# A change to a kernel

A Trainium2 kernel in raw Bass. Each change is traced through the code before it is run; then its result is given, and at the end why.

## The inputs

The reference program's inputs, by name, type and shape:

~~~text
x: float32 [16, 56, 128]
ctx_1024: float32 [16, 1500, 128]
mask_Bx1xSxS2_if1: int32 [16, 1, 56, 1500]
g_xattn: float32 [2]
g_ffn: float32 [2]
L0_xattn_Wv: float32 [8, 8]
L0_xattn_Wk: float32 [8, 8]
L0_xattn_Wq: float32 [8, 8]
L0_xattn_Wo: float32 [128, 128]
L0_xattn_bo: float32 [128]
L0_ffn_gate_w: float32 [128, 8]
L0_ffn_sh_gate: float32 [128, 256]
L0_ffn_sh_up: float32 [128, 256]
L0_ffn_sh_down: float32 [256, 128]
L0_ffn_rt_gate: float32 [8, 128, 256]
L0_ffn_rt_up: float32 [8, 128, 256]
L0_ffn_rt_down: float32 [8, 256, 128]
L1_xattn_Wq: float32 [1024, 128]
L1_xattn_bq: float32 [1024]
L1_xattn_Wkv: float32 [2048, 128]
L1_xattn_bkv: float32 [2048]
L1_xattn_Wo: float32 [128, 1024]
L1_xattn_bo: float32 [128]
L1_ffn_w_gate: float32 [512, 128]
L1_ffn_w_up: float32 [512, 128]
L1_ffn_w_down: float32 [128, 512]
~~~

## The kernel

This version passes the check below. Parts that the changes do not touch are left out, as marked.

~~~python
import concourse.bass as bass
from concourse import mybir
from contextlib import ExitStack
import math
import struct
F32 = mybir.dt.float32
F16 = mybir.dt.float16
BF16 = mybir.dt.bfloat16
I32 = mybir.dt.int32
ALU = mybir.AluOpType
ACT = mybir.ActivationFunctionType
AX = mybir.AxisListType
def wait(engine, semaphore, value):
    if not isinstance(value, int) or value > 0:
        engine.wait_ge(semaphore, value)
def flamingo_kernel(nc, x, ctx_in, mask, g_xattn, g_ffn,
                    wv0, wk0, wq0, wo0, bo0, gate_w, sh_gate, sh_up, sh_down, rt_gate, rt_up, rt_down,
                    wq1, bq1, wkv1, bkv1, wo1, bo1, w_gate, w_up, w_down, out):
    B, S, E = x.shape
    S2 = ctx_in.shape[1]
    H = 16
    D0 = E // H
# ... lines 23 to 27 left out
    TT = NTOK // 128
    HALF = NTOK // 2
    G = 4
    HG = H // G
# ... lines 32 to 39 left out
    T1 = ROWS // 128
# ... lines 41 to 48 left out
    SCALE0 = float(E) ** -0.5
# ... lines 50 to 54 left out
    EARLY = (B - 2) * S // 128
    ctx = ExitStack()
    with ctx:
# ... lines 58 to 60 left out
        def sem(name):
            if name not in sems:
                sems[name] = ctx.enter_context(nc.semaphore(name))
            return sems[name]
        ident = sb("ident", [128, 128])
# ... lines 66 to 69 left out
        place = sb("place", [128, HG, 32])
# ... lines 71 to 76 left out
        x_tok = sb("x_tok", [128, TT, E])
        x_norm = sb("x_norm", [128, TT, E])
# ... lines 79 to 114 left out
        c_in = [sb(f"c_in{p}", [KP, KC, E]) for p in range(2)]
# ... lines 116 to 118 left out
        row_inv = sb("row_inv", [128, 2, T1])
# ... lines 120 to 144 left out
        out0_w = carve([128, 4, 128])
# ... lines 146 to 149 left out
        sum_3 = carve([KP, 3, E])
        sum_1 = carve([KP, E])
# ... lines 152 to 163 left out
        sum_6 = carve([KP, 6, E])
# ... lines 165 to 169 left out
        block_diag = carve([128, 3, E])
        wo0_sb = carve([128, E])
        wo0_t = carve([128, E])
# ... lines 173 to 190 left out
        c_split1 = carve([128, 2, KC, E], F16)
        c_keep1 = [carve([128, 2, KC, E], F16)[0:KP],
                   g_w[:].rearrange("p e i -> p (e i)")[0:KP, 0:KC * E].bitcast(F16)
                   .rearrange("p (n c e) -> p n c e", c=KC, n=2)]
        c_t1 = [carve([128, 2, KC, 128], F16) for _ in range(2)]
        GROUPS1 = [(0, 4), (4, T1)]
        before_p1 = at[0]
        p1 = [carve([128, 2, KC, 128 * (b - a)], F16) for a, b in GROUPS1]
# ... lines 199 to 205 left out
        silu0 = carve([128, 2, 512])
        act0 = carve([128, 2, 512])
        act_split = [carve([128, 2, 512], F16) for _ in range(3)]
        g_flat, u_flat = (w[:].rearrange("p e i -> p (e i)") for w in (g_w, u_w))
        words = 3 * JC * 128
        w_round = g_flat[:, 0:words].rearrange("p (n j h) -> p n j h", n=3, j=JC)
        tern_words = words // 2
        halves1 = [t.bitcast(F16).rearrange("p (n c k) -> p n c k", n=2, c=KC)
                   for t in (u_flat[:, tern_words:tern_words + KC * 128], wg_sb[:].rearrange("p n j h -> p (n j h)"))]
        w_tern, w_tern_t = (t.bitcast(BF16).rearrange("p (n j h) -> p n j h", n=3, j=JC)
                            for t in (g_flat[:, words:words + words // 2], u_flat[:, 0:words // 2]))
        at[0] = 0
        xq = carve([128, TT, E], BF16)
        xq_t = carve([128, TT, 128], BF16)
        hq = carve([128, 2, INNER1], BF16)
# ... lines 221 to 226 stand in the diff
        T_BANK = 6
        def score_banks1(par, t):
            first = 3 * ((t + par) % 2)
            return bank[:, first:first + 3, 0:4 * KP]
        def pair(u):
            return bank[:, 3 + 2 * (u % 2):5 + 2 * (u % 2), :]
        def pair_flat(u, dt=F32):
            t = pair(u).rearrange("p a b -> p (a b)")
            return t if dt is F32 else t.bitcast(dt)
        def pair_chunks(u, cols):
            return pair_flat(u)[0:KP, 0:UC * 128].rearrange("p (c n) -> p c n", n=128)[:, :, 0:cols]
        block = ctx.enter_context(nc.Block())
        RING0 = [("s", 0, 0), ("prep", 0), ("s", 0, 1), ("spread", 0), ("s", 0, 2), ("prep", 1), ("s", 0, 3), ("s", 0, 4),
                 ("s", 0, 5), ("neg", 0), ("s", 1, 0), ("s", 1, 1), ("spread", 1), ("s", 1, 2), ("s", 1, 3), ("s", 1, 4),
                 ("s", 1, 5), ("neg", 1)]
        def ring0(*what):
            return pair(RING0.index(what))
        def wait_ring0(pe, b, par, *what):
            k, at_b, at_par = RING0.index(what) - 2, b, par
            while True:
                if k < 0:
                    k, at_b, at_par = k + len(RING0), b - 1, 1 - par
                fixed = isinstance(at_b, int)
# ... lines 250 to 273 left out
        def wait_apart(engine, name, *waits):
            for semaphore, count in waits:
                wait(engine, semaphore, count)
            engine.sem_inc(sem(f"passed_{name}"), 1)
# ... lines 278 to 285 left out
        def per_use(b, par, n):
            if isinstance(b, int):
# ... lines 288 to 295 left out
        def early_turned(t):
            return bank[:, T_BANK, 128 * (t % 4):128 * (t % 4 + 1)]
# ... lines 298 to 300 left out
        assert EARLY == TT - 1
        def in_bank_7(t):
            return bank[:, 7, 128 * (t % 4):128 * (t % 4 + 1)]
        def load(engine, name, pairs):
            for dst, src in pairs:
                few = src.shape[-1] * src.shape[0] <= 1024 or len(src.shape) == 2 and src.shape[1] <= 8
                engine.dma_start(dst, src, allow_slow_non_contiguous=few).then_inc(sem(name), 16)
        def sync_load_context(sp, layer, b, par):
            if layer == 0:
                wait_apart(sp, "sp", (sem("low0"), b - 1))
                wait_apart(sp, "sp", (sem("c_sum0"), b - 1))
            else:
                wait_apart(sp, "sp", (sem("split_done1"), b - 1))
# ... lines 314 to 316 left out
            wait_apart(sp, "sp", (sem("mask_done"), b))
# ... lines 318 to 320 left out
            wait_apart(sp, "sp", (sem("st0"), (b - 1) * (2 * NP)))
            for g in range(G):
                if g % 2 == 0:
                    wait_apart(sp, "sp", (sem(f"ct_done0_{g // 2}"), b + 1))
                rows = 64 * (g % 2)
                sp.dma_start(c_stack[par][0:64, g], c_t0[rows:rows + 64, g // 2]).then_inc(sem(f"stack{par}_{g}"), 16)
                sp.dma_start(c_stack[par][64:96, g], c_t0[rows:rows + 32, g // 2]).then_inc(sem(f"stack{par}_{g}"), 16)
        def sync_keep(sp, b, par):
            wait_apart(sp, "sp", (sem("split_done1"), b + 1))
            wait_apart(sp, "sp", (sem("pv_done1"), 4 * (b - 1)))
            sp.dma_start(c_keep1[par], c_split1[0:KP]).then_inc(sem("kept1"), 16)
        def turned1(b, par, t):
            return sem(f"turned1_{(t + par) % 2}"), 56 * (b - par) + 16 * ((T1 * par + t) // 2 + 1)
        def sync_turn1(sp, b, par, t):
            grp = 0 if t < GROUPS1[1][0] else 1
            first = GROUPS1[grp][0]
            if t == first:
                wait_apart(sp, "sp", (sem("pv_done1"), 4 * (b - 1) + 2 * grp + 2))
            wait_apart(sp, "sp", (sem("low_done1"), b * T1 + t + 1))
            sp.dma_start_transpose(p1[grp][:, 1, :, 128 * (t - first):128 * (t - first + 1)],
                                   halves1[(t + par) % 2][:, 1].rearrange("p c k -> p (c k)"))\
# ... lines 342 to 350 stand in the diff
            wait_apart(sp, "sp", (sem("u_scaled1"), 2 * (b - 1) + grp + 1))
            sp.dma_start(x_norm_t[:, 128 * a:128 * z],
                         inverse_rows[par, 128 * a:128 * z].unsqueeze(0).broadcast_to((128, 128 * (z - a))))\
                .then_inc(sem("inverse1"), 16)
        def sync_turn_context1(sp, b, par):
            wait_apart(sp, "sp", (sem("split_done1"), b + 1))
            wait_apart(sp, "sp", (sem("scores1"), (b - 1) * T1))
            sp.dma_start_transpose(c_t1[par].rearrange("p n c k -> p (n c) k"), c_split1.rearrange("p n c e -> p (n c e)"))\
                .then_inc(sem("c_turned1"), 16)
        @block.sync
        def _(sp):
            load(sp, "in_x", [(x_tok[:], x.rearrange("b s e -> (b s) e").rearrange("(t p) e -> p t e", p=128))])
            for n, w in enumerate((wq0, wk0, wv0)):
                sp.dma_start(w8[:, n, :], w.unsqueeze(0).broadcast_to((H, D0, D0))).then_inc(sem("in_w8"), 16)
            load(sp, "in_w0", [(wo0_sb[:], wo0), (bo0_col[:], bo0.rearrange("(e o) -> e o", o=1))])
            sync_load_context(sp, 0, 0, 0)
            sync_load_mask(sp, 0)
            sync_load_context(sp, 0, 1, 1)
            def layer0(b, par, first, last):
# ... lines 370 to 377 left out
                else:
                    if not (isinstance(b, int) and b + 2 >= B):
                        sync_load_context(sp, 0, b + 2, par)
                    sync_stack(sp, b + 1, 1 - par)
                    if not (isinstance(b, int) and b + 2 >= B):
                        sync_load_mask(sp, b + 2)
            sync_stack(sp, 0, 0)
            sync_load_mask(sp, 1)
            batches(sp, layer0)
            sp.wait_ge(sem("c_sum0"), B)
            sync_load_context(sp, 1, 0, 0)
            sync_load_context(sp, 1, 1, 1)
            sp.wait_ge(sem("st0"), B * 2 * NP)
            load(sp, "in_down0", [
                (d_w[:, 0:NE].rearrange("p e c h -> p (e c) h"), rt_down.rearrange("e (c p) h -> p (e c) h", p=128)),
                (d_w[:, NE], sh_down.rearrange("(c p) h -> p c h", p=128))])
            sp.wait_ge(sem("w_tern"), 3)
            sync_keep(sp, 0, 0)
            def layer1(b, par, first, last):
                if not (isinstance(b, int) and b + 2 >= B):
                    sync_load_context(sp, 1, b + 2, par)
# ... lines 399 to 414 stand in the diff
                sp.dma_start(out.rearrange("b s e -> (b s) e")[128 * t:128 * (t + 1), :], x_tok[:, t, :])\
                    .then_inc(sem("stored"), 16)
            sp.wait_ge(sem("stored"), 16 * TT)
        def pool_rstd(pool, number, tiles_before, tiles):
            a, z = tiles
            pool.wait_ge(sem("ln_var"), tiles_before + z - a)
            pool.tensor_scalar(rstd[:, a:z], mean_var[:, a:z, 1], EPS, None, ALU.add).then_inc(sem("ln_eps"), 1)
            pool.wait_ge(sem("ln_eps"), number + 1)
            pool.tensor_tensor(rstd[:, a:z], rstd[:, a:z], half_neg[:, a:z], ALU.pow).then_inc(sem("ln_rstd"), 1)
        def pool_high1(pool, b, par, t):
            wait_apart(pool, "pool", (sem("exp_done1"), b * T1 + t + 1), (sem("turned_high1"), 2 * (b * T1 + t - 1)))
            pool.tensor_copy(halves1[(t + par) % 2][:, 0, :, 0:KP], e_row[(t + par) % 2][:].rearrange("p (c k) -> p c k", c=KC))\
                .then_inc(sem("high_done1"), 1)
        def pool_context1(pool, b, par):
            pool.wait_ge(sem("high1"), b + 1)
# ... lines 430 to 432 left out
        def _(pool):
            for m in (bq1_pad, ident, ident16, ident_b, expert_row, spread_w, row_of):
                pool.memset(m[:], 0.0).then_inc(sem("const_0"), 1)
            for m in (ones_f, head_of, place):
# ... lines 437 to 439 left out
            for m in (ident, ident16, ident_b):
# ... lines 441 to 444 left out
            pool.affine_select(out=place[:], in_=place[:], compare_op=ALU.is_ge, fill=0.0, base=0,
# ... lines 446 to 453 left out
            pool.affine_select(out=place[:], in_=place[:], compare_op=ALU.is_ge, fill=0.0, base=D0 - 1,
# ... lines 455 to 490 left out
            def divide0(b, par, h):
                pool.wait_ge(sem("inv0"), b * 2 + (h + 1))
                if par == 0 and h == 0 and not (isinstance(b, int) and b < 2):
# ... lines 494 to 500 left out
            def layer0(b, par, first, last):
                if not last:
                    mask0(b + 1, 1 - par)
                if not first:
                    divide0(b - 1, 1 - par, 0)
                if not (isinstance(b, int) and b + 2 >= B):
# ... lines 507 to 509 left out
                if not first:
# ... lines 511 to 513 left out
                if isinstance(b, int) and b < 2:
# ... lines 515 to 546 left out
            def layer1(b, par, first, last):
# ... lines 548 to 552 left out
            pool_rstd(pool, 4, 3 * TT, (0, EARLY))
            pool_rstd(pool, 5, 3 * TT + EARLY, (EARLY, TT))
        def pe_norm_t(pe, layer):
            pe.wait_ge(sem("ln_norm"), TT * (layer + 1))
            wait(pe, sem("const"), 1)
            for t in range(TT):
                pe.transpose(bank[:, t // 4, 128 * (t % 4):128 * (t % 4 + 1)], x_norm[:, t, :], ident[:])\
                    .then_inc(sem("ln_turned"), 1)
        def pe_block_turn(pe, ready, tiles, where, name="block_ready"):
            pe.wait_ge(sem(name), ready)
            for t in tiles:
                pe.transpose(where(t), block_t[:, 128 * t:128 * (t + 1)], ident[:]).then_inc(sem("block_turned"), 1)
        def pe_norm_half(pe, tiles):
            pe.wait_ge(sem("ln_norm"), TT * 2 + tiles[-1] + 1)
            for t in tiles:
                pe.transpose(in_bank_7(t), x_norm[:, t, :], ident[:]).then_inc(sem("ln_turned"), 1)
        def pe_rows0(pe, b, par, t):
            if t % 2 == 0:
                pe.wait_ge(sem(f"stack{par}_{t // 2}"), per_use(b, par, 32))
            wait(pe, sem("max_done0"), b * T0 + t)
# ... lines 573 to 576 left out
        def pe_neg0(pe, b, par, h, place):
            pe.wait_ge(sem("negc0"), b * 2 + (h + 1))
            for t in range(4):
                last = pe.matmul(place[:, 0, R0 * t:R0 * (t + 1)], negc[:, t:t + 1].broadcast_to((R0, 128)), ident16[0:R0, 0:R0],
                                 start=True, stop=True)
            if h == 0:
                last = pe.matmul(place[:, 1, 0:S], none_valid[:].broadcast_to((R0, 128)), ident16[0:R0, 0:S],
# ... lines 584 to 600 left out
        def pe_pv0(pe, b, par, h, i):
            if i == 0:
                wait(pe, sem("u_raw0"), b * 2 + h)
# ... lines 604 to 616 left out
        def pe_spread0(pe, b, h, place):
            pe.wait_ge(sem("u_raw0"), b * 2 + (h + 1))
            pe.matmul(place[:, 0, 0:R0], spread_w[:].rearrange("p a b -> p (a b)"), u_raw[h][:], start=True, stop=True)\
                .then_inc(sem("spread0"), 1)
        def pe_proj0(pe, b, place):
            pe.wait_ge(sem("u_done0"), b * 2)
            for n in range(4):
                last = pe.matmul(place[:, 1, 0:2 * S].rearrange("p (b s) -> p b s", b=2), out0_w[:, n, :],
                                 u0[:, :, n // 2, S * (n % 2):S * (n % 2 + 1)], start=(n == 0), stop=(n == 3))
            last.then_inc(sem("projected0"), 2)
        def pe_prep0(pe, b, n, place):
            pe.wait_ge(sem("low0"), b + 1)
            if isinstance(b, int) and b == 0 and n == 0:
                pe.wait_ge(sem("const"), 3)
            into = place.rearrange("p a b -> p (a b)").bitcast(F16)
# ... lines 632 to 641 left out
        def projected1():
            return bank[:, T_BANK, 0:2 * S]
        def turned_half1():
            return bank[:, T_BANK, :].bitcast(F16)[:, 0:UC * 128]
        def pe_turn1(pe, b, par, t, u, after_proj=False):
            if u == 0:
                pe.wait_ge(sem("high_done1"), b * T1 + t + 1)
            wait(pe, sem("high_copied1"), 2 * (b * T1 + t) + u)
            if after_proj:
                pe.wait_ge(sem("block_done1"), b)
            if isinstance(b, int) and b == B - 1 and t in (3, 4) and u == 0:
                pe.wait_ge(sem("residual"), 2 * TT + (4 if t == 3 else EARLY))
            for c in range(UC):
                last = pe.transpose(turned_half1()[:, 128 * c:128 * (c + 1)], halves1[(t + par) % 2][:, 0, UC * u + c, :],
                                    ident16[:])
            last.then_inc(sem("turned_high1"), 1)
        def pe_proj1(pe, b):
            pe.wait_ge(sem("u_scaled1"), b * 2)
            for h in range(H):
# ... lines 661 to 666 stand in the diff
                    pe.wait_ge(sem("ct_done1"), 2)
                else:
                    pe.wait_ge(sem("c_turned1"), b * 16)
            wait(pe, sem("exp_done1"), b * T1 + t - 1)
            for k in range(3):
                for ql, cl in ((0, 0), (0, 1), (1, 0)):
                    last = pe.matmul(score_banks1(par, t)[:, k, :], q1[:, ql, b, 128 * t:128 * (t + 1)],
                                     c_t1[par][:, cl, 4 * k:4 * k + 4, 0:KP],
                                     start=(ql == 0 and cl == 0), stop=(ql == 1))
            last.then_inc(sem("scores1"), 1)
        def pe_pv1(pe, b, par, grp, first, end):
            a, z = GROUPS1[grp]
            cols = 128 * (z - a)
            if first == 0:
                for t in (z - 2, z - 1):
                    pe.wait_ge(*turned1(b, par, t))
                pe.wait_ge(sem("high_copied1"), 2 * (b * T1 + z))
                wait(pe, sem("u_scaled1"), 2 * b + grp)
                if grp == 0:
                    pe.wait_ge(sem("kept1"), (b + 1) * 16)
            for c in range(first, end):
                for cl, pl in ((0, 0), (0, 1), (1, 0)):
                    last = pe.matmul(bank[:, U_BANK, 0:cols], c_keep1[par][:, cl, c, :], p1[grp][0:KP, pl, c, :],
                                     start=(c == 0 and cl + pl == 0), stop=(c == KC - 1 and cl == 1))
                if c in (UC - 1, KC - 1):
                    last.then_inc(sem("pv_done1"), 1)
        @block.tensor
        def _(pe):
# ... lines 695 to 703 stand in the diff
                h, half = n // 2, n % 2
                if n >= 3:
                    pe.wait_ge(sem("q0_low"), n - 2)
                pe.matmul(bank[0:96, n % 3, 0:HALF], a_heads[:, h].rearrange("p a b -> p (a b)"),
                          x_norm_t[:, HALF * half:HALF * (half + 1)], start=True, stop=True)\
                    .then_inc(sem("q0_made"), 1)
                if n == 8:
                    pe.wait_ge(sem("w0_place"), G + 4)
                    pe.wait_ge(sem("w0_sb"), 1)
# ... lines 713 to 721 stand in the diff
            pe.wait_ge(sem("const_set"), 4)
            for t in range(4):
                pe_rows0(pe, 0, 0, t)
            pe.wait_ge(sem("ct_done0_0"), 1)
            pe_neg0(pe, 0, 0, 0, pair(0))
            pe_rows0(pe, 0, 0, 4)
            def layer0(b, par, first, last):
                for h in range(2):
                    before = (b, par, 0) if h == 1 else (b - 1, 1 - par, 1)
                    after = (b, par, 1) if h == 0 else (b + 1, 1 - par, 0)
                    has_before, has_after = h == 1 or not first, h == 0 or not last
                    for i in range(NP):
                        if has_before:
                            pe_pv0(pe, *before, i)
                        if i in (1, 4) and has_after:
# ... lines 737 to 741 left out
                        if i == 1 and not first:
                            wait_ring0(pe, b, par, "spread", h)
                            pe_spread0(pe, b - 1, h, ring0("spread", h))
                            if h == 0 and par == 1 and not (isinstance(b, int) and b < 3):
# ... lines 746 to 768 left out
            for n in range(8):
                last = pe.transpose(bank[:, 3 + n // 4, 128 * (n % 4):128 * (n % 4 + 1)], wo1_sb[:, n, :], ident[:])
# ... lines 771 to 782 left out
            pe.wait_ge(sem("residual"), TT)
# ... lines 784 to 796 left out
            for t in range(TT):
                last = pe.transpose(bank[0:NE, t // 4, 128 * (t % 4):128 * (t % 4 + 1)], one_hot[:, t, :], ident[:])
# ... lines 799 to 801 left out
            for t in range(TT):
                last = pe.transpose(in_banks_56(t), x_norm[:, t, :], ident[:])
            last.then_inc(sem("xs_turned"), 1)
            def hot_rows(n):
                half, e = n // (NE + 1), n % (NE + 1)
                if e < NE:
                    a, z = FFN_HALVES[half]
                    r = half * NE + e
                    wait(pe, sem("hot_mask"), r)
# ... lines 811 to 837 left out
            for m in range(UNITS0):
# ... lines 839 to 850 left out
                wait(pe, sem("act0"), m - 1)
# ... lines 852 to 890 left out
            pe.wait_ge(sem("q1_low"), 2 * H)
            pe_scores1(pe, 0, 0, 0)
            def layer1(b, par, first, last):
                for t in range(T1):
                    if t < T1 - 1:
                        pe_scores1(pe, b, par, t + 1)
                    elif not last:
                        pe_scores1(pe, b + 1, 1 - par, 0)
                    turn = (b, par, t - 1) if t > 0 else (b - 1, 1 - par, T1 - 1)
                    has_turn = not (first and t == 0)
                    proj = t == T1 - 1 and par == 0 and not first
                    if t >= 5:
                        product = (b, par, 0, 3 * (t - 5), 3 * (t - 4))
                    elif t < 2:
                        product = (b - 1, 1 - par, 0, 3 * (t + 2), 3 * (t + 3))
# ... lines 906 to 912 stand in the diff
                    elif has_turn:
                        pe_turn1(pe, *turn, 0)
                    if has_product:
                        pe_pv1(pe, *product[:4], middle)
                    if has_turn:
                        pe_turn1(pe, *turn, 0 if proj else 1, proj)
                    if has_product and middle < product[4]:
                        pe_pv1(pe, *product[:3], middle, product[4])
                    if proj:
                        pe_turn1(pe, *turn, 1)
                    if last and t in (3, 4):
                        pe.wait_ge(sem("high_copied1"), 2 * (b * T1 + t))
# ... lines 925 to 930 stand in the diff
            def up1(t):
                wait(pe, sem("act1"), t - 1)
                for n in range(2):
                    pe.matmul(bank[:, 2 * (t % 2) + n, :], xq_t[:, t, :],
                              w_tern_t[:, n].rearrange("p a b -> p (a b)"), start=True, stop=True)\
                        .then_inc(sem("up1"), 1)
            def down1(t):
                pe.wait_ge(sem("hq"), t + 1)
                into = bank[:, 4 + t % 2, :].bitcast(BF16)
                for j in range(JC):
                    last = pe.transpose(into[:, 128 * j:128 * (j + 1)], hq[:, t % 2, 128 * j:128 * (j + 1)], ident_b[:])
                if t == LATE_AT:
                    pe.wait_ge(sem("xq"), 2)
                    last = pe.transpose(into[:, 512:640], xq[:, TT - 1, :], ident_b[:])
                last.then_inc(sem("hq_turned"), 1)
                pe.wait_ge(sem("hq_t"), t + 1)
                wait(pe, sem("final"), t - 1)
                if t == 1:
                    pe.wait_ge(sem("residual"), 3 * TT)
# ... lines 950 to 954 left out
            for t in range(EARLY):
# ... lines 956 to 959 left out
            for t in range(TT):
                if t + 1 < TT:
                    if t + 1 == EARLY:
# ... lines 963 to 966 left out
                if t == 1:
                    pe_block_turn(pe, 4, range(EARLY, TT), late_turned)
                down1(t)
        def act_norm_t(act, layer):
            for n in range(2):
                act.wait_ge(sem("ln_turned"), TT * layer + (4 if n == 0 else TT))
                cols = 512 if n == 0 else NTOK - 512
                act.copy(x_norm_t[:, 512 * n:512 * n + cols], bank[:, n, 0:cols]).then_inc(sem("ln_t"), 1)
# ... lines 975 to 978 left out
        def act_u0(act, b, par, h):
            act.wait_ge(sem("pv_done0"), b * 2 + (h + 1))
            if not (isinstance(b, int) and b == 0):
                act.wait_ge(sem("spread0"), b * 2 + (h - 1))
                act.wait_ge(sem("u_done0"), b * 2 + (h - 1))
            act.copy(u_raw[h][:], bank[:, U_BANK, 0:R0]).then_inc(sem("u_raw0"), 1)
        def act_block0(act, b, place):
            act.wait_ge(sem("projected0"), b)
            act.activation(block_t[:, bass.ds((b - 2) * S, 2 * S)], place[:, 1, 0:2 * S],
                           ACT.Identity, bias=bo0_col[:]).then_inc(sem("block_done0"), 2)
        def act_block1(act, b):
            act.wait_ge(sem("projected1"), b)
            act.activation(block_t[:, bass.ds((b - 2) * S, 2 * S)], projected1(),
                           ACT.Identity, bias=bias1[:]).then_inc(sem("block_done1"), 2)
        def act_exp1(act, b, par, t):
            act.wait_ge(sem("max_done1"), b * T1 + t + 1)
            wait(act, sem("low_done1"), b * T1 + t - 1)
            wait(act, sem("inv_done1"), (b - 1) * T1 + t + 1)
            act.activation(e_row[(t + par) % 2][:].rearrange("p (a k) -> p a k", a=3), score_banks1(par, t), ACT.Exp,
                           bias=neg_shift[:, t:t + 1], accum_out=row_sum[:, t:t + 1]).then_inc(sem("exp_done1"), 1)
        def act_high1(act, b, par, t, u):
            grp = 0 if t < GROUPS1[1][0] else 1
            at = t - GROUPS1[grp][0]
            act.wait_ge(sem("turned_high1"), 2 * (b * T1 + t) + u + 1)
            if at == 0:
# ... lines 1004 to 1009 stand in the diff
                act.wait_ge(sem("ct_turned1"), 2)
                wait(act, sem("c_turned1"), 16 * (b - 1))
                act.wait_ge(sem("kept1"), 16 * b)
            act.copy(c_split1[0:KP, 0], c_in[par][:]).then_inc(sem("high1"), 1)
        def act_context0(act, b, par, n, place):
            act.wait_ge(sem("ct_turned0"), 2 * b + n + 1)
            if not (isinstance(b, int) and b == 0):
                for g in (2 * n, 2 * n + 1):
                    act.wait_ge(sem(f"stack{1 - par}_{g}"), per_use(b - 1, 1 - par, 32))
            act.copy(c_t0[:, n].rearrange("p c k -> p (c k)"),
                     place.rearrange("p a b -> p (a b)").bitcast(F16)[:, 0:KC * 128]).then_inc(sem(f"ct_done0_{n}"), 1)
        @block.scalar
        def _(act):
            def load_table(function):
                act.activation(warm[:], ones_f[:, 0:1], function).then_inc(sem("warm"), 1)
            load(act, "in_gates", [(gates[:, 0:2], g_xattn.rearrange("(o n) -> o n", o=1).broadcast_to((128, 2))),
                                   (gates[:, 2:4], g_ffn.rearrange("(o n) -> o n", o=1).broadcast_to((128, 2)))])
            load(act, "in_ffn0", [
                (gate_w_sb[:], gate_w),
                (g_w[:, 0:NE, :], rt_gate.rearrange("e h i -> h e i")), (g_w[:, NE, :], sh_gate),
                (u_w[:, 0:NE, :], rt_up.rearrange("e h i -> h e i")), (u_w[:, NE, :], sh_up)])
            bkv = bkv1.rearrange("(k two part d) -> two part d k", two=2, part=2, d=D1)
            act.wait_ge(sem("const_0"), 1)
            bq = bq1.rearrange("(k two p) -> two p k", two=2, p=D1)
            load(act, "in_w1", [(bq1_pad[0:64, :, 0], bq[0]), (bq1_pad[64:128, :, 1], bq[1]),
                                (bo1_col[:], bo1.rearrange("(e o) -> e o", o=1))])
            for two in range(2):
                load(act, "in_bv", [(bv1_col[64 * two:64 * two + 64], bkv[two, 1])])
            load(act, "in_wf", [(wg_sb[:, 0], w_gate.rearrange("(j p) h -> p j h", p=128)),
                                (wg_sb[:, 1], w_up.rearrange("(j p) h -> p j h", p=128)),
                                (wg_sb[:, 2], w_down.rearrange("h (j p) -> h j p", p=128))])
# ... lines 1041 to 1047 stand in the diff
                act.wait_ge(sem("q0_made"), n + 1)
# ... lines 1049 to 1056 stand in the diff
                    for i in range(NP):
                        if i == NP - 1 and (h == 1 or not first):
                            act_u0(act, *((b, par, 0) if h == 1 else (b - 1, 1 - par, 1)))
                        act_exp0(act, b, par, h, i)
                        if h == 0 and i in (0, 2) and not last:
                            act_context0(act, b + 1, 1 - par, i // 2, ring0("prep", i // 2))
                        if h == 0 and i == 1 and par == 1 and not (isinstance(b, int) and b < 3):
                            act_block0(act, b - 1, ring0("spread", 0))
            batches(act, layer0)
            act_u0(act, B - 1, 1, 1)
            def gu_high(third):
                part = slice(3 * third, 3 * third + 3)
                for w, split in ((g_w, g_split), (u_w, u_split)):
                    act.copy(split[:, part, 0, :], w[:, part, :]).then_inc(sem("gu_high"), 1)
            act.wait_ge(sem("gu_scaled"), 2)
# ... lines 1072 to 1079 left out
            for n in range(2):
                act.copy(wo1_t[:, 4 * n:4 * n + 4, :].rearrange("p a b -> p (a b)"), bank[:, 3 + n, :]).then_inc(sem("w1_t"), 1)
# ... lines 1082 to 1103 left out
            for n in range(2):
                cols = 512 if n == 0 else NTOK - 512
                last = act.copy(one_hot_t[:, 512 * n:512 * n + cols], bank[0:NE, n, 0:cols])
            last.then_inc(sem("hot_t"), 1)
            act.wait_ge(sem("xs_turned"), 1)
            for a, z in FFN_HALVES:
                act.copy(xs_split[:, 0, a:z], bank[:, 5 if a == 0 else 6, 0:z - a]).then_inc(sem("xs_t"), 1)
            def hot_mask_out(n):
                half, e = n // (NE + 1), n % (NE + 1)
                if e < NE:
# ... lines 1114 to 1116 left out
                    wait(act, sem("x_exp"), r - 1)
                    act.copy(hot_mask[r % 2][:, 0:z - a], bank[:, 0, 0:z - a]).then_inc(sem("hot_mask"), 1)
            def act_high(m):
                a, z = FFN_HALVES[m // (UNITS0 // 2)]
                act.wait_ge(sem("act0"), m + 1)
                wait(act, sem("down0"), m - 2)
                act.copy(act_split[m % 3][:, 0, 0:z - a], act0[:, m % 2, 0:z - a]).then_inc(sem("act_high"), 1)
# ... lines 1124 to 1130 left out
            def norm_half_out(tiles):
                act.wait_ge(sem("ln_turned"), TT * 2 + tiles[-1] + 1)
                act.wait_ge(sem("xn_t"), 3)
                act.copy(x_norm_t[:, 128 * tiles[0]:128 * (tiles[-1] + 1)], bank[:, 7, 0:128 * len(tiles)])\
# ... lines 1135 to 1139 left out
            act.copy(xn_split[:, 0, :], x_norm_t[:]).then_inc(sem("xn_t"), 1)
            for m in range(UNITS0):
                a, z = FFN_HALVES[m // (UNITS0 // 2)]
                act.wait_ge(sem("up0"), 2 * m + 1)
                wait(act, sem("act0"), m - 1)
# ... lines 1145 to 1152 left out
                if m in (19, 21):
                    for n in ((0, 1), (2,))[(m - 19) // 2]:
                        act.wait_ge(sem("w_turned"), n + 1)
                        act.copy(w_tern_t[:, n].rearrange("p a b -> p (a b)"), tern_turned(n)).then_inc(sem("w_t"), 1)
                if m == UNITS0 // 2 + 16:
                    norm_half_out(range(4))
            act_high(UNITS0 - 1)
            for n in range(2 * H):
                h, half = n % H, n // H
                if n == H:
                    norm_half_out(range(4, TT))
                act.wait_ge(sem("q1_made"), n + 1)
                act.activation(q1[:, 0, 8 * half:8 * half + 8, S * h:S * (h + 1)],
                               bank[:, n % 4, 0:HALF].rearrange("p (b s) -> p b s", s=S), ACT.Identity,
                               bias=q_bias[:, h:h + 1]).then_inc(sem("q1_high"), 1)
                if n == 1:
                    block_out(1)
# ... lines 1170 to 1175 stand in the diff
                    has_turn = not (first and t == 0)
                    proj = t == T1 - 1 and par == 0 and not first
                    if proj:
                        act_block1(act, b)
                    elif has_turn:
                        act_high1(act, *turn, 0)
                    if t < T1 - 1:
                        act_exp1(act, b, par, t + 1)
                    elif not last:
                        act_exp1(act, b + 1, 1 - par, 0)
                    if proj:
                        act_high1(act, *turn, 0)
                    if has_turn:
                        act_high1(act, *turn, 1)
# ... lines 1190 to 1195 stand in the diff
            act.copy(xq_t[:, 0:EARLY].rearrange("p a b -> p (a b)"), bank[:, 4, 0:64 * EARLY].bitcast(BF16)).then_inc(sem("xq_t"), 1)
            def turned_h(t):
                act.wait_ge(sem("hq_turned"), t + 1)
                wait(act, sem("down1"), t - 1)
                if t == LATE_AT:
                    act.copy(xq_t[:, TT - 1, :], bank[:, 4 + t % 2, 256:320].bitcast(BF16)).then_inc(sem("xq_t"), 1)
                act.copy(hq_t[:, t % 2].rearrange("p a b -> p (a b)"), bank[:, 4 + t % 2, 0:256].bitcast(BF16))\
                    .then_inc(sem("hq_t"), 1)
            for t in range(TT):
                act.wait_ge(sem("up1"), 2 * t + 1)
                wait(act, sem("act1"), t - 1)
                act.activation(silu1[:, t % 2, :], bank[:, 2 * (t % 2), :], ACT.Silu, scale=x_deq[:, t, 0:1])\
                    .then_inc(sem("silu1"), 1)
                if t == 1:
                    act_block1(act, B)
                    act.wait_ge(sem("block_done1"), B)
# ... lines 1212 to 1215 left out
        def dve_stats(dve, layer, tiles):
            for t in tiles:
                if layer == 0:
                    dve.wait_ge(sem("in_x"), 16)
                else:
                    dve.wait_ge(sem("residual"), TT * (layer - 1) + t + 1)
# ... lines 1222 to 1230 left out
        def dve_residual(dve, turned, gate, tiles, where):
            dve.wait_ge(sem("block_turned"), turned)
            for t in tiles:
                dve.scalar_tensor_tensor(x_tok[:, t, :], where(t), tanh_g[:, gate:gate + 1], x_tok[:, t, :],
                                         ALU.mult, ALU.add).then_inc(sem("residual"), 1)
# ... lines 1236 to 1244 left out
        def dve_neg0(dve, b, par, h, place):
# ... lines 1246 to 1251 left out
            dve.tensor_copy(q0[96:97, b, HALF_ROWS * h:HALF_ROWS * (h + 1)], place[96:97, 0, 0:HALF_ROWS])\
                .then_inc(sem("neg_row0"), 1)
            if h == 0:
                wait(dve, sem("pv_done0"), (b - 1) * 2)
                dve.tensor_copy(any_row[par][:], place[0:KP, 1, 0:S]).then_inc(sem("any_row0"), 1)
        def dve_inv0(dve, b, h, place):
            dve.wait_ge(sem("spread0"), b * 2 + (h + 1))
            if not (isinstance(b, int) and b == 0 and h == 0):
                dve.wait_ge(sem("u_done0"), b * 2 + h)
            dve.reciprocal(inv_b[:], place[:, 0, 0:R0]).then_inc(sem("inv0"), 1)
# ... lines 1262 to 1266 left out
        def dve_max1(dve, b, par, t):
            dve.wait_ge(sem("scores1"), b * T1 + t + 1)
            wait(dve, sem("max_done1"), (b - 1) * T1 + t + 1)
# ... lines 1270 to 1272 left out
            wait(dve, sem("exp_done1"), (b - 1) * T1 + t + 1)
            dve.tensor_tensor(neg_shift[:, t:t + 1], neg_max[:, t:t + 1], lift[:], ALU.add).then_inc(sem("max_done1"), 1)
        def dve_inv1(dve, b, par, t):
            dve.wait_ge(sem("exp_done1"), b * T1 + t + 1)
            dve.reciprocal(row_inv[:, par, t:t + 1], row_sum[:, t:t + 1]).then_inc(sem("inv_done1"), 1)
        def dve_scale1(dve, b, par, grp):
            a, z = GROUPS1[grp]
            dve.wait_ge(sem("pv_done1"), b * 4 + 2 * grp + 2)
            dve.wait_ge(sem("inverse1"), (b * 2 + grp + 1) * 16)
            if grp == 0 and par == 0:
                wait(dve, sem("projected1"), b)
            dve.tensor_tensor(u1[:, par, 128 * a:128 * z], bank[:, U_BANK, 0:128 * (z - a)], x_norm_t[:, 128 * a:128 * z],
                              ALU.mult).then_inc(sem("u_scaled1"), 1)
        def dve_low1(dve, b, par, t):
            dve.wait_ge(sem("high_done1"), b * T1 + t + 1)
            if not (isinstance(b, int) and b == 0 and t < 2):
# ... lines 1289 to 1292 left out
                              half[:, 0, :, 0:KP], ALU.subtract).then_inc(sem("low_done1"), 1)
        @block.vector
        def _(dve):
            fold_twice = struct.unpack("<f", struct.pack("<I", 0x54005400))[0]
            for p in range(2):
                row = c_stack[p][96:97].rearrange("p g c k -> p (g c k)").bitcast(F32)
                dve.memset(row, fold_twice).then_inc(sem("const_set"), 1)
            dve.memset(q0_flat[:, B * ROWS:], 0.0).then_inc(sem("const_set"), 1)
            dve.memset(unfold[:], 1.0 / FOLD).then_inc(sem("const_set"), 1)
            dve_stats(dve, 0, range(TT))
            dve_norm(dve, 0, range(TT))
            dve.wait_ge(sem("in_w8"), 16 * 3)
            dve.wait_ge(sem("const"), 10)
            for n in range(3):
                dve.tensor_tensor(block_diag[:, n, :].rearrange("p (h d) -> p h d", d=D0),
# ... lines 1308 to 1314 stand in the diff
                dve.tensor_tensor(a_heads[:, HG * g:HG * (g + 1)],
                                  bank[:, 2, 32 * g:32 * g + 32].unsqueeze(1).unsqueeze(1).broadcast_to(shape),
                                  place[:].unsqueeze(2).broadcast_to(shape), ALU.mult).then_inc(sem("w0_place"), 1)
            dve.wait_ge(sem("v_const"), 1)
            for n in range(4):
                a, odd = n // 2, n % 2
                dve.tensor_copy(v_heads[:, n, :].rearrange("p (j r) -> p j r", r=32)[:, :, 1 + D0 * odd:1 + D0 * (odd + 1)],
                                block_diag[:, 2, :].rearrange("p (a j o d) -> p a j o d", a=2, j=4, o=2)[:, a, :, odd, :])\
                    .then_inc(sem("w0_place"), 1)
            for p in range(2):
                dve.memset(c_pv[p][:], 0.0).then_inc(sem("pv_zero"), 1)
                dve.memset(c_sum[p][:], 0.0).then_inc(sem("pv_zero"), 1)
            dve.wait_ge(sem("pv_zero"), 4)
            for p in range(2):
                dve.memset(c_pv[p][:, :, :, 0:1], 1.0).then_inc(sem("pv_const"), 1)
# ... lines 1330 to 1343 left out
            def layer0(b, par, first, last):
                for h in range(2):
# ... lines 1346 to 1349 left out
                    if not first:
# ... lines 1351 to 1385 left out
            dve.tensor_tensor(x_norm[:], x_norm[:], score[:].unsqueeze(2).broadcast_to((128, TT, E)), ALU.mult)\
# ... lines 1387 to 1409 left out
            def ternary(step):
# ... lines 1411 to 1416 left out
                elif step == 3:
                    dve.wait_ge(sem("w_abs_all"), 1)
                    dve.tensor_scalar(w_mean[:], bank[:, 7, 0:3], 1.0 / (INNER1 * E), 1e-5, ALU.mult, ALU.max)\
# ... lines 1420 to 1435 left out
            for m in range(UNITS0):
# ... lines 1437 to 1443 left out
                wait(dve, sem("act_low"), m - 1)
# ... lines 1445 to 1471 left out
            def layer1(b, par, first, last):
                for t in range(T1):
                    nxt = (b, par, t + 1) if t < T1 - 1 else (b + 1, 1 - par, 0)
                    if t in (2, 5) and not first:
# ... lines 1476 to 1478 left out
                    if last and t == 5:
                        dve_residual(dve, 2 * TT + EARLY, 1, range(4, EARLY), early_turned)
# ... lines 1481 to 1484 left out
                    if last and t == 5:
                        dve_stats(dve, 3, range(EARLY))
                    if last and t == T1 - 1:
                        dve_norm(dve, 4, range(EARLY))
            batches(dve, layer1)
            def quantise(call, a, z):
# ... lines 1491 to 1504 left out
                dve.tensor_tensor(x, x, scale.unsqueeze(2).broadcast_to((128, z - a, E)), ALU.mult).then_inc(sem("xq_s"), 1)
# ... lines 1506 to 1512 left out
            quantise(0, 0, EARLY)
# ... lines 1514 to 1518 left out
            for t in range(TT):
                if t == 2:
                    dve_residual(dve, 3 * TT, 1, range(EARLY, TT), late_turned)
                    dve_stats(dve, 3, range(EARLY, TT))
                if t == LATE_AT:
                    dve_norm(dve, 5, range(EARLY, TT))
                    quantise(1, EARLY, TT)
# ... lines 1526 to 1543 left out
                wait(dve, sem("hq_turned"), t - 1)
# ... lines 1545 to 1566 left out
~~~

## The check

Each version is built for the chip and then run in the instruction-level simulator with its race detector on. The run must end, and the outputs must be finite and agree with the reference within bounds. A version can fail by a data race, a semaphore race, a deadlock, NaN or inf, wrong values, a read of memory that it has not written, or a refusal by the build. The simulator fills memory that was never written with NaN and refuses most reads of bytes that still belong to an earlier tile.

## Change 1, to the kernel above

~~~diff
--- before.py
+++ after.py
@@ -221,6 +221,7 @@
         hq_t = carve([128, 2, JC, 128], BF16)
         silu1 = carve([128, 2, INNER1])
         act1 = carve([128, 2, INNER1])
+        inverse_row = place[0:4].rearrange("p g d -> p (g d)")
         inverse_rows = nc.dram_tensor("inverse_rows", [2, ROWS], F32, kind="Internal").ap()
         bank = ctx.enter_context(nc.psum_tensor("bank", [128, 8, 512], F32))
         U_BANK = 7
@@ -342,9 +343,9 @@
                 .then_inc(turned1(b, par, t)[0], 16)
         def sync_inverse_out1(sp, b, par, grp):
             a, z = GROUPS1[grp]
-            wait_apart(sp, "sp", (sem("inv_done1"), b * T1 + z))
-            sp.dma_start(inverse_rows[par, 128 * a:128 * z].rearrange("(t p) -> p t", p=128), row_inv[:, par, a:z],
-                         allow_slow_non_contiguous=True).then_inc(sem("inverse_out1"), 16)
+            wait_apart(sp, "sp", (sem("inverse_row1"), 2 * b + grp + 1))
+            sp.dma_start(inverse_rows[par, 128 * a:128 * z].rearrange("(t p) -> t p", p=128), inverse_row[0:z - a, :])\
+                .then_inc(sem("inverse_out1"), 16)
         def sync_inverse_back1(sp, b, par, grp):
             a, z = GROUPS1[grp]
             wait_apart(sp, "sp", (sem("inverse_out1"), (2 * b + grp + 1) * 16))
@@ -399,16 +400,19 @@
                 for t in range(T1):
                     sync_turn1(sp, b, par, t)
                     if t == 1 and not first:
+                        sync_inverse_out1(sp, b - 1, 1 - par, 1)
+                    if t == 2 and not first:
                         sync_inverse_back1(sp, b - 1, 1 - par, 1)
                     if t == 5:
+                        sync_inverse_out1(sp, b, par, 0)
+                    if t == 6:
                         sync_inverse_back1(sp, b, par, 0)
-                    if t in (3, T1 - 1):
-                        sync_inverse_out1(sp, b, par, t // 4)
                     if t == 2 and not last:
                         sync_turn_context1(sp, b + 1, 1 - par)
                     if t == GROUPS1[1][0] and not last:
                         sync_keep(sp, b + 1, 1 - par)
             batches(sp, layer1)
+            sync_inverse_out1(sp, B - 1, 1, 1)
             sync_inverse_back1(sp, B - 1, 1, 1)
             for t in range(TT):
                 sp.wait_ge(sem("final"), t + 1)
@@ -661,6 +665,13 @@
                 last = pe.matmul(projected1().rearrange("p (b s) -> p b s", b=2),
                                  out1_w[:, h, :], u1[:, :, S * h:S * (h + 1)], start=(h == 0), stop=(h == H - 1))
             last.then_inc(sem("projected1"), 2)
+        def inverse_turned():
+            return bank[0:4, T_BANK, 384:512]
+        def pe_inverse1(pe, b, par, grp):
+            a, z = GROUPS1[grp]
+            pe.wait_ge(sem("inv_done1"), b * T1 + z)
+            pe.wait_ge(sem("high_copied1"), 2 * (b * T1 + (T1 if grp == 1 else GROUPS1[0][1])))
+            pe.transpose(inverse_turned()[0:z - a], row_inv[:, par, a:z], ident[:]).then_inc(sem("inverse_turned1"), 1)
         def pe_scores1(pe, b, par, t):
             if t == 0:
                 if isinstance(b, int) and b == 0:
@@ -695,9 +706,9 @@
             pe_norm_t(pe, 0)
             pe.wait_ge(sem("diag"), 3)
             pe.matmul(bank[:, 2, 0:E], block_diag[:, 0, :], block_diag[:, 1, :], start=True, stop=True)\
-                .then_inc(sem("w0_a"), 1)
+                .then_inc(sem("w0_made"), 1)
             pe.wait_ge(sem("in_w0"), 32)
-            pe.transpose(bank[:, 3, 0:E], wo0_sb[:], ident[:]).then_inc(sem("w0_wo"), 1)
+            pe.transpose(bank[:, 3, 0:E], wo0_sb[:], ident[:]).then_inc(sem("w0_made"), 1)
             pe.wait_ge(sem("ln_t"), 2)
             pe.wait_ge(sem("w0_place"), G)
             for n in range(2 * H):
@@ -713,9 +724,9 @@
                     for k in range(4):
                         last = pe.matmul(bank[:, 4, 128 * k:128 * (k + 1)], v_heads[:, k, :], wo0_t[:],
                                          start=True, stop=True)
-                    last.then_inc(sem("w0_out"), 1)
+                    last.then_inc(sem("w0_made"), 1)
                 if n == 20:
-                    pe.wait_ge(sem("w0_out_sb"), 1)
+                    pe.wait_ge(sem("w0_sb"), 2)
                     for k in range(2):
                         pe_prep0(pe, 0, k, pair(k))
             pe.wait_ge(sem("q0_low"), 2 * H)
@@ -906,7 +917,16 @@
                     else:
                         product = (b - 1, 1 - par, 1, 4 * (t - 2), 4 * (t - 1))
                     has_product = t >= 5 or not first
-                    middle = product[4] if t == 1 else product[3] + 2
+                    middle = product[4] if t == 1 else product[3] + (3 if t == 5 else 2)
+                    if t == 1 and not first:
+                        pe_inverse1(pe, b - 1, 1 - par, 1)
+                    if t == 5:
+                        pe_inverse1(pe, b, par, 0)
+                    if t in (1, 5) and has_product:
+                        pe_pv1(pe, *product[:4], product[3] + 1)
+                        product = (*product[:3], product[3] + 1, product[4])
+                    if t in (1, 5) and (t == 5 or not first):
+                        pe.wait_ge(sem("inverse_row1"), 2 * b + t // 5)
                     if proj:
                         pe.wait_ge(sem("high_copied1"), 2 * (b * T1 + t - 1))
                         pe_proj1(pe, b)
@@ -925,6 +945,7 @@
                         pe_block_turn(pe, B - 2, range(4) if t == 3 else range(4, EARLY), early_turned, "block_done1")
             batches(pe, layer1)
             pe_turn1(pe, B - 1, 1, T1 - 1, 0)
+            pe_inverse1(pe, B - 1, 1, 1)
             pe_pv1(pe, B - 1, 1, 0, 6, KC)
             pe_turn1(pe, B - 1, 1, T1 - 1, 1)
             pe_pv1(pe, B - 1, 1, 1, 0, KC)
@@ -1004,6 +1025,11 @@
                 wait(act, sem("pv_done1"), 4 * (b - 1) + 2 * grp + u + 1)
             act.copy(p1[grp][:, 0, UC * u:UC * (u + 1), 128 * at:128 * (at + 1)],
                      turned_half1().rearrange("p (c r) -> p c r", c=UC)).then_inc(sem("high_copied1"), 1)
+        def act_inverse1(act, b, grp):
+            act.wait_ge(sem("inverse_turned1"), 2 * b + grp + 1)
+            wait(act, sem("inverse_out1"), (2 * b + grp) * 16)
+            a, z = GROUPS1[grp]
+            act.copy(inverse_row[0:z - a], inverse_turned()[0:z - a]).then_inc(sem("inverse_row1"), 1)
         def act_split1(act, b, par):
             act.wait_ge(sem(f"ctx_in1_{par}"), per_use(b, par, 16))
             if not (isinstance(b, int) and b == 0):
@@ -1041,7 +1067,7 @@
             act.wait_ge(sem("in_gates"), 32)
             act.activation(tanh_g[:], gates[:], ACT.Tanh).then_inc(sem("tanh_g"), 1)
             act_norm_t(act, 0)
-            act.wait_ge(sem("w0_wo"), 1)
+            act.wait_ge(sem("w0_made"), 2)
             act.copy(wo0_t[:], bank[:, 3, 0:E]).then_inc(sem("w0_sb"), 1)
             for n in range(2 * H):
                 h, half = n // 2, n % 2
@@ -1049,8 +1075,8 @@
                 act.copy(q0[0:96, 8 * half:8 * half + 8, S * h:S * (h + 1)],
                          bank[0:96, n % 3, 0:HALF].rearrange("p (b s) -> p b s", s=S)).then_inc(sem("q0_high"), 1)
                 if n == 10:
-                    act.wait_ge(sem("w0_out"), 1)
-                    act.copy(out0_w[:].rearrange("p a e -> p (a e)"), bank[:, 4, :]).then_inc(sem("w0_out_sb"), 1)
+                    act.wait_ge(sem("w0_made"), 3)
+                    act.copy(out0_w[:].rearrange("p a e -> p (a e)"), bank[:, 4, :]).then_inc(sem("w0_sb"), 1)
             load_table(ACT.Exp)
             def layer0(b, par, first, last):
                 for h in range(2):
@@ -1170,6 +1196,10 @@
             load_table(ACT.Exp)
             def layer1(b, par, first, last):
                 for t in range(T1):
+                    if t == 1 and not first:
+                        act_inverse1(act, b - 1, 1)
+                    if t == 5:
+                        act_inverse1(act, b, 0)
                     if t == 1 and not last:
                         act_split1(act, b + 1, 1 - par)
                     turn = (b, par, t - 1) if t > 0 else (b - 1, 1 - par, T1 - 1)
@@ -1190,6 +1220,7 @@
             act_exp1(act, 0, 0, 0)
             batches(act, layer1)
             act_high1(act, B - 1, 1, T1 - 1, 0)
+            act_inverse1(act, B - 1, 1)
             act_high1(act, B - 1, 1, T1 - 1, 1)
             load_table(ACT.Silu)
             act.wait_ge(sem("xq_turned"), 1)
@@ -1308,7 +1339,7 @@
                                   w8[:, n, :].unsqueeze(1).broadcast_to((128, H, D0)),
                                   head_of[:].unsqueeze(2).broadcast_to((128, H, D0)), ALU.mult).then_inc(sem("diag"), 1)
             dve.wait_ge(sem("diag"), 3)
-            dve.wait_ge(sem("w0_a"), 1)
+            dve.wait_ge(sem("w0_made"), 1)
             dve.memset(v_heads[:], 0.0).then_inc(sem("v_const"), 1)
             for g in range(G):
                 shape = (128, HG, 3, 32)
~~~

### Trace

1. The diff, in its order.
- `inverse_row`: a view of `place[0:4]`; `HG` = 16/4 = 4, so it is 4 partitions by 128 fp32. No new space.
- `sync_inverse_out1`: waits `inverse_row1` and stores `inverse_row[0:z - a, :]` to DRAM `inverse_rows`.
- sync `layer1`: out of group 1 of b-1 at t=1, back at t=2; out of group 0 at t=5, back at t=6; one out after `batches`.
- `inverse_turned` (bank 6, partitions 0-3, columns 384:512) and `pe_inverse1`: waits `inv_done1` and `high_copied1`, increments `inverse_turned1`.
- PE start: `w0_a`, `w0_wo`, `w0_out` become `w0_made`; `w0_out_sb` becomes a second count of `w0_sb`.
- PE `layer1`: `middle` is 3 past the start at t=5; `pe_inverse1` at t=1 and t=5; one product chunk, then a wait on `inverse_row1`.
- PE tail: `pe_inverse1(pe, B - 1, 1, 1)` after the u=0 turn of the last tile.
- `act_inverse1`, called at t=1, at t=5 and in the ACT tail.
- ACT and DVE waits renamed to match `w0_made` and `w0_sb`.

2. Sizes. The products cover chunks 0-3 (t=5), 3-6 (t=6), 6-9 (t=0) and 9-12 (t=1), so `KC` = 12, `UC` = 6 and `T1` = 7. Thus `ROWS` = 896 and S = 56. `turned1` advances 56 per batch, that is 16·7/2, which agrees. `EARLY == TT - 1` holds for B = 16 (TT = 7, EARLY = 784//128 = 6). The groups are (0,4) and (4,7).

3. Do the merged startup semaphores let a wait pass early? The `w0_made` increments are three PE instructions: the product into bank 2, the transpose into bank 3 and the last of the bank 4 products. The Trainium skill's TensorE page states that matmuls complete in program order, so counts 1, 2 and 3 name those three. DVE waits 1, ACT waits 2 then 3. `w0_sb` is incremented by two ACT copies, and ScalarE's queue is strict FIFO; PE waits 1 at n=8 and 2 at n=20. Closed by these single-engine increments.

4. Is `place` free to be overwritten? Its printed reader outside the Pool setup is the DVE `place[:].unsqueeze(2)` multiply in layer 0 setup, which increments `w0_place`; PE waits `w0_place` for `G` before its first `q0` product. The ACT copies occur in layer 1, after that chain. The other uses of the word `place` in the functions are parameters, apart from the Pool memset and the two `affine_select` calls that build it before that multiply. The bytes read by the store are written by `act.copy(inverse_row[0:z - a], ...)`, and `inverse_row1` is waited first. Reuse: ACT waits `inverse_out1` at `(2 * b + grp) * 16`, so the preceding store has landed. Closed.

5. Operand legality: the transpose takes `row_inv[:, par, a:z]`, 128 partitions by 4 or 3, and gives 4 or 3 partitions by 128 fp32 in one bank. ACT reads PSUM and writes SBUF. The DMA reads SBUF. All of these engine and memory pairs are allowed.

6. PE steady loop, group 0 at t=5 of batch b. `pe_inverse1(b, par, 0)` needs `high_copied1` ≥ 2·(7b+4). Turns run one tile late: the turn of tile 3, u=0 and u=1, is in iteration t=4. The ACT copies for it run in ACT's iteration 4 through `act_high1`. At t=5 the count is therefore reachable. `inv_done1` ≥ 7b+4 needs the reciprocals of tiles 0-3. `inverse_row1` ≥ 2b+1 is met by the ACT call at the start of its t=5. No cycle here.

7. Group 1 at t=1 of batch b, called with b-1. The wait is `high_copied1` ≥ 2·(7(b-1)+7) = 14b. Tile 6 of b-1 is turned at t=0 of batch b, with both halves issued there, so at t=1 the count 14b can come. For b=1 that is 14; for b=8, 112. `inverse_row1` ≥ 2b is the 2b-th copy. Closed.

8. Product splitting. At t=5, `middle` = 3; chunk 0 first, then `product` starts at 1 and `pe_pv1` covers 1-3; the final part is skipped since 3 < 3 is false. At t=1, chunk 9, then 10-12. No chunk is lost or repeated.

9. Bank 6 sharing. `turned_half1()` takes 768 fp16, that is words 0:384, so columns 384:512 do not overlap it, and the `high_copied1` and `inverse_row1` waits, with `block_done1` after `pe_proj1`, separate PE writes from ACT reads in the loop. One place is different: in the last batch at t=4 PE puts early tiles 4 and 5 in columns 0:256, which DVE reads in its t=5 `dve_residual`. The wait for `2 * TT + EARLY` sits in `pe_turn1` of tile 4, and the new `pe_inverse1` of t=5 precedes it. No printed wait of `pe_inverse1` covers that DVE read: `inv_done1` ≥ 7·15+4 concerns tile 3. The columns are disjoint but bank and quadrant are the same, and the skill's PSUM page calls simultaneous access there a collision. Whether the two overlap in time depends on DVE lines that are left out. It is a possible fault. Early tile 3, which does lie in 384:512, is covered by the `residual` wait of `pe_turn1` for tile 3 at t=4.

10. PE tail, B = 16. The order is
`pe_turn1(pe, B - 1, 1, T1 - 1, 0)`
`pe_inverse1(pe, B - 1, 1, 1)`
`pe_pv1(pe, B - 1, 1, 0, 6, KC)`
`pe_turn1(pe, B - 1, 1, T1 - 1, 1)`.
Unlike t=1 in the loop, the inverse here lies between the two halves of the last tile. Its wait, with grp = 1, is `2 * (b * T1 + T1)` = 2·(105+7) = 224. What can `high_copied1` be by then? Each `act_high1` adds one. Tiles 0..5 of batch 15 and all earlier ones make 2·(105+6) = 222; the u=0 half of tile 6 makes 223.

11. Can count 224 come from elsewhere? It is the `act_high1(act, B - 1, 1, T1 - 1, 1)` copy, which waits `turned_high1` ≥ 2·(105+6)+1+1 = 224. That increment is from the u=1 `pe_turn1`, issued by PE after the stopped wait. ACT itself is further blocked: after its u=0 copy it calls `act_inverse1`, waiting `inverse_turned1` ≥ 32, which is the transpose PE has not issued. So PE waits for ACT's u=1 copy, and ACT waits for PE's inverse transpose. The sync engine's last store waits `inverse_row1` ≥ 32 and never runs either. The printed lines close the cycle on every schedule.

12. Sync ordering otherwise: out at t=1 precedes back at t=2, out at t=5 precedes back at t=6, each with matching counts; ACT's `inverse_out1` waits refer to earlier stores only. No earlier stall is found.

13. Weighing. The cycle at the tail (223 available, 224 required) is certain. The bank 6 collision in the last batch at t=5 would be met slightly earlier, but only if the accesses overlap. The forecast is a deadlock, with PE held at the `high_copied1` wait of the last `pe_inverse1`.

Verdict before the run: it deadlocks (chance of passing: 3 in 100).

### Result

The version failed with a data race.

~~~text
PsumBankConflict: PSUM bank conflict (core 0): DVE READ(bank) and the earlier PE WRITE(bank) both use PSUM bank 6, partitions 0-31, and nothing orders them: the earlier instruction is PE instruction #7896 and engine DVE is only synchronized with PE instructions through #7886.
Prior Instruction I-5930 :  PE Matmult wait:S[high_copied1]>=218 out=[dt.float32@bank_set+3456:[[4096, 4], [1, 128]]] in=[dt.float32@ident_set:[[128, 128], [1, 128]], dt.float32@row_inv_set+7:[[14, 128], [1, 4]]] start_tensor_calc=True stop_tensor_calc=True is_transpose=True tile_size=(128, 32) tile_position=(0, 0)  update:S[inverse_turned1]++1
Current Instruction I-9197 : DVE TensorScalarPtr wait:S[block_turned]>=20 out=[dt.float32@x_tok_set+512:[[896, 128], [1, 128]]] in=[dt.float32@bank_set+3072:[[4096, 128], [1, 128]], dt.float32@tanh_g_set+1:[[4, 128], [1, 1]], dt.float32@x_tok_set+512:[[896, 128], [1, 128]]] op0=AluOpType.mult reverse0=False op1=AluOpType.add reverse1=False apply_transpose=False is_tensor_scalar_addr=False is_scalar_tensor_tensor=True is_tensor_tensor_scan=False negate_second_output=False  update:S[residual]++1
~~~

## Trying a fix

Step 9 found this: PE #7896, `high_copied1` >= 218, is the group 0 inverse in batch 15; DVE's read at +3072, waiting `block_turned` >= 20, is early tile 4. The missing wait is `residual` >= 20. Steps 10 and 11's tail cycle at 224 is mended too.

~~~diff
--- before.py
+++ after.py
@@ -922,4 +922,6 @@
                         pe_inverse1(pe, b - 1, 1 - par, 1)
                     if t == 5:
+                        if last:
+                            pe.wait_ge(sem("residual"), 2 * TT + EARLY)
                         pe_inverse1(pe, b, par, 0)
                     if t in (1, 5) and has_product:
@@ -946,8 +948,9 @@
             batches(pe, layer1)
             pe_turn1(pe, B - 1, 1, T1 - 1, 0)
-            pe_inverse1(pe, B - 1, 1, 1)
             pe_pv1(pe, B - 1, 1, 0, 6, KC)
             pe_turn1(pe, B - 1, 1, T1 - 1, 1)
+            pe_inverse1(pe, B - 1, 1, 1)
             pe_pv1(pe, B - 1, 1, 1, 0, KC)
+            pe.wait_ge(sem("inverse_row1"), 2 * B)
             def up1(t):
                 wait(pe, sem("act1"), t - 1)
@@ -1221,6 +1224,6 @@
             batches(act, layer1)
             act_high1(act, B - 1, 1, T1 - 1, 0)
+            act_high1(act, B - 1, 1, T1 - 1, 1)
             act_inverse1(act, B - 1, 1)
-            act_high1(act, B - 1, 1, T1 - 1, 1)
             load_table(ACT.Silu)
             act.wait_ge(sem("xq_turned"), 1)
~~~

PE now waits for `residual` 20 before the inverse; `pe_turn1` already needed that count in the same iteration, before any product, so no new cycle is expected. In the tail both halves reach `high_copied1` 224 before the inverse, and `inverse_row1` 32 guards later PE writes to bank 6. The remaining risk is a hidden race or stall in the left-out tail lines. A pass is likely. Chance of passing: 88 in 100.

The patched version failed with a semaphore race.

~~~text
SemaphoreRace: SP (I-646) increments semaphore 137:inverse1 from 496 to 512 and is not ordered after DVE (I-9250)'s wait for it >= 496, which can be met by SP (I-638) (incremented it to 496) and also by this update: on hardware the wait may pass after either.
~~~

### A second try, on top of the first

The run shows that the bank conflict and the tail cycle are gone: the last copy back, which needs `inverse_row1` 32, now runs, and another fault shows. It is SP's I-646, group 1 of batch 15, raising `inverse1` from 496 to 512. DVE's I-9250 waits for (15 * 2 + 0 + 1) * 16 = 496 in `dve_scale1`, group 0. SP waits only for `u_scaled1` 30, group 1 of batch 14, and `inverse_out1` 512; neither covers I-638, which makes 496. Likely the old store's 128-partition shape carried that order over all engines, and the new store of 3 rows does not. The repair has SP wait for 496 before the last copy. In the loop `low_done1` likely gives the order, so only the tail needs it.

~~~diff
--- before.py
+++ after.py
@@ -414,4 +414,5 @@
             batches(sp, layer1)
             sync_inverse_out1(sp, B - 1, 1, 1)
+            sp.wait_ge(sem("inverse1"), (2 * B - 1) * 16)
             sync_inverse_back1(sp, B - 1, 1, 1)
             for t in range(TT):
~~~

The increment to 512 is now issued after all increments that DVE's wait for 496 counts, so it is safe. SP issued I-638 earlier in its own order, and that copy needs nothing issued after the new wait, so no cycle arises. What remains is a further race in the tail, where the smaller stores may have removed another order, or wrong values. A pass is likely. Chance of passing: 85 in 100.

The patched version passed the check.

The run confirms the three parts together, not each alone; the patched version was not run on a chip. It cures both races and the tail cycle. It adds order in the tail: the inverse follows the u=1 half, and the last copy back waits for the one before. The closing `inverse_row1` wait may be more order than needed.

"before any product" is false of the failing version: chunk 0 precedes `pe_turn1` at t=5. "SP waits only for" omits `inverse_row1` 32. That `low_done1` protects the loop was a guess at left-out DVE lines.

## Why change 1 failed

The accesses use disjoint columns, but the rule goes by bank and quadrant. Before the change, the `residual` wait in `pe_turn1` of tile 4 preceded the next PE write to bank 6; the change put `pe_inverse1` ahead of it. The Trainium skill's PSUM page states that a TensorE write overlapping a VectorE read there raises `PSUM_COLLISION`, and that the reads mostly return wrong data. Whether the two overlap in time on a chip was not run.

The second race has its own rule: an increment that a `>=` wait did not count, but that could help to meet it in place of one that it counted, must be ordered after the wait, or after the increments that it counted. The Trainium skill's DMA page says that a DMA's semaphore write lands after the earlier writes of its own engine alone, and that the slowest dimension sets how many engines are used. A store of 3 rows therefore says nothing for the other engines of a 128-partition copy. That the old store's shape gave this order is likely, not shown.

The trace in hindsight. Step 9 found the very pair, then left it as "a possible fault" because overlap "depends on DVE lines that are left out". Step 13 repeated that with "only if the accesses overlap" and ranked the tail deadlock first. The unchecked assumption was that the detector needs overlap in time. The check's data race is two accesses that nothing orders. Neither printed wait of `pe_inverse1` is on `residual`, the count that the read raises, and the access comes in the t=5 trip of the last batch, before the tail is reached.

Steps 10 and 11 hold by the printed counts. That deadlock was not run, since the race stopped the run first. The patched version lacks it: both PE and ACT place the inverse after the u=1 half.

Step 12 checked the sync engine for matching counts and for stalls. It did not ask whether the last increment of `inverse1` could help to meet DVE's earlier wait, which is what the second message reports.

To carry over. When a change adds a write to a shared PSUM bank, check in each special-case trip that every other engine's earlier access to that bank and quadrant is ordered before the new write, not merely before the next old one. Unordered accesses met first in the program outrank a certain deadlock at its tail. When a change reshapes or moves a DMA, check also that each later increment of a semaphore is still ordered after the earlier waits on it, or after the increments that they count.
